# A change to a kernel

A Trainium2 kernel in Tile for eight cores. Each change is traced through the code before it is run; then its result is given, and at the end why.

## The inputs

From the reference program:

~~~python
kernel_name = 'mk_adaln_d1_jaxref_r8_9634cd'
~~~

The reference program's inputs, by name, type and shape, before any split over the cores:

~~~text
L0_attn_hidden_states: bfloat16 [4, 256, 256]
L0_attn_Wq: bfloat16 [256, 2048]
L0_attn_Wk: bfloat16 [256, 2048]
L0_attn_Wv: bfloat16 [256, 2048]
L0_attn_Wo: bfloat16 [2048, 256]
L0_ffn_w_gate: bfloat16 [1024, 256]
L0_ffn_w_up: bfloat16 [1024, 256]
L0_ffn_w_down: bfloat16 [256, 1024]
L0_c: bfloat16 [4, 256]
L0_wmod: bfloat16 [256, 1536]
~~~

## The kernel

This version passes the check below.

~~~python
import concourse.bass as bass
from concourse import mybir
from concourse.libnrt import (
    TRN2_NUM_CORES_PER_NODE,
    PhysicalAddress,
    get_dma_mask_from_physical,
    logical_to_physical_core_id,
)
BF = mybir.dt.bfloat16
F32 = mybir.dt.float32
U32 = mybir.dt.uint32
ALU = mybir.AluOpType
ACTF = mybir.ActivationFunctionType
AX = mybir.AxisListType
NEG = -1.0e30
ROOT_SCALE = 128.0 ** -0.25
EPS = 1e-5
ARMS = 4 * TRN2_NUM_CORES_PER_NODE
def input_shard_spec():
    pair = ("core_a", "core_b")
    return {
        "L0_attn_hidden_states": (pair, None, None),
        "L0_c": (pair, None),
        "L0_attn_Wq": (None, "hbm"),
        "L0_attn_Wk": (None, "hbm"),
        "L0_attn_Wv": (None, "hbm"),
        "L0_attn_Wo": ("hbm", None),
        "L0_ffn_w_gate": (pair + ("hbm",), None),
        "L0_ffn_w_up": (pair + ("hbm",), None),
        "L0_ffn_w_down": (None, pair + ("hbm",)),
    }
WARM, KEEP = 6, 4
ORDER = """Bp3 Bp1 Be3A Vp0 Be1A Bp0 Ve0D Bp7 Be0D Bp6 Be7A Sp00 Be6D Bp4 Bp5 X000 Be4A X100 Sp03 E000 Be5D Vp2 E100 Bp2
X003 Ve2A X103 Sp12 R00 Be2D Vp3 E003 N000G E103 Sp02 X012 N100G Vp1 X112 Ve3A X102 Fp E112 X002 Sp01 Tp00 R03
E102 Fe N003G Sp11 E002 Xo Te00 Mp Fs N103G X001 E012 R02 Mr Ms X101 N002G E001 Tp03 Mg Sp13 E101 N102G Te03 Gp
X013 Ve1A Op03 R01 Tp02 X113 Ge N001G Op00 X111 Sp10 E113 Te02 N101G X010 Oe00A H4 E013 Oe03D Tp01 X110 Wp00
E010 H0 Op02 R13 Te01 Wp03 E110 R12 N013G X011 Op01 Oe02A N112D R10 N113G Oe01A N012D Wp02 N010D E011 Tp12 N110D
H6 Wp01 E111 Te12 Tp13 H7 Pa Op12 R11 Te13 Tp10 Ps Oe12A H3 N011D Op13 N111D Te10 H2 Tp11 Oe13A Op10 Te11 H5
Wp13 Oe10A Op11 H1 Wp12 Oe11A Wp11 Rw rp Wp10 Rp D"""
def kernel(tc, ins, outs):
    nc = tc.nc
    x, c = ins["L0_attn_hidden_states"], ins["L0_c"]
    wq, wk, wv, wo = (ins["L0_attn_W" + k] for k in "qkvo")
    wg, wu, wd, wmod = ins["L0_ffn_w_gate"], ins["L0_ffn_w_up"], ins["L0_ffn_w_down"], ins["L0_wmod"]
    out = outs[0]
    PE, ACT, DVE, POOL = (mybir.EngineType.PE, mybir.EngineType.Activation, mybir.EngineType.DVE,
                          mybir.EngineType.Pool)
    with (
        tc.sbuf_pool(name="sb", bufs=1) as sb,
        tc.sbuf_pool(name="wk", bufs=8) as wkp,
        tc.psum_pool(name="ps3", bufs=3) as ps3,
        tc.psum_pool(name="ps", bufs=2) as ps,
        tc.psum_pool(name="ps1", bufs=1) as ps1,
    ):
        def psum(tag, shape, dt=F32):
            pool = {"acc": ps1, "proj": ps3}.get(tag, ps)
            return pool.tile(shape, dt, tag=tag, name=tag)
        xt = sb.tile([128, 2, 256], BF, name="xt")
        nc.sync.dma_start(out=xt[:], in_=x[:, :, :].rearrange("b (t p) d -> p (b t) d", p=128))
        cT = sb.tile([128, 2, 1], BF, name="cT")
        with nc.allow_non_contiguous_dma(reason="tiny"):
            nc.scalar.dma_start(out=cT[:], in_=c[:, :].rearrange("b (k p) -> p k b", p=128))
        nc.scalar.preload_act_table_set("natural_log_exp_and_others")
        wm = sb.tile([128, 2, 1536], BF, name="wm")
        wmv = wmod[:, :].rearrange("(k p) f -> p k f", p=128)
        wqs = sb.tile([128, 2, 1024], BF, name="wqs")
        wks = sb.tile([128, 2, 1024], BF, name="wks")
        wvs = sb.tile([128, 2, 1024], BF, name="wvs")
        wos = sb.tile([128, 8, 256], BF, name="wos")
        wgn = sb.tile([128, 256], BF, name="wgn")
        wun = sb.tile([128, 256], BF, name="wun")
        wdn = sb.tile([128, 2, 128], BF, name="wdn")
        def load_w(dst, src, hh):
            s = slice(512 * hh, 512 * hh + 512)
            nc.sync.dma_start(out=dst[:, :, s], in_=src[:, s].rearrange("(k p) f -> p k f", p=128))
        nc.sync.dma_start(out=wm[:, :, 0:512], in_=wmv[:, :, 0:512])
        load_w(wks, wk, 0)
        load_w(wqs, wq, 0)
        load_w(wvs, wv, 0)
        load_w(wks, wk, 1)
        load_w(wqs, wq, 1)
        nc.sync.dma_start(out=wm[:, :, 512:1536], in_=wmv[:, :, 512:1536])
        load_w(wvs, wv, 1)
        nc.sync.dma_start(out=wos[:], in_=wo[:, :].rearrange("(h p) f -> p h f", p=128))
        nc.sync.dma_start(out=wgn[:], in_=wg[:, :])
        nc.sync.dma_start(out=wun[:], in_=wu[:, :])
        nc.sync.dma_start(out=wdn[:], in_=wd[:, :].rearrange("(k p) f -> p k f", p=128))
        zer = sb.tile([128, 512], BF, name="zer")
        epst = sb.tile([128, 1], F32, name="epst")
        ident = sb.tile([128, 128], BF, name="ident")
        every = sb.tile([128, 8, 256], BF, name="every")
        part = sb.tile([128, 256], BF, name="part")
        recv = sb.tile([128, 8, 256], BF, name="recv")
        fin = sb.tile([128, 256], BF, name="fin")
        wmine = sb.tile([128, 768], BF, name="wmine")
        wall = sb.tile([128, 8, 768], BF, name="wall")
        st = sb.tile([128, 2, 6], F32, name="st")
        mv = sb.tile([128, 2, 2], F32, name="mv")
        rs = sb.tile([128, 2], F32, name="rs")
        xh = sb.tile([128, 2, 256], BF, name="xh")
        with tc.manual_schedule(engines={POOL}):
            nc.gpsimd.memset(ident[:].bitcast(U32), 0)
            nc.gpsimd.affine_select(out=ident[:], in_=ident[:], pattern=[[-1, 128]], compare_op=ALU.not_equal,
                                    fill=1.0, base=0, channel_multiplier=1)
            pid_p = nc.gpsimd.partition_id()
            half_p = nc.gpsimd.snap(pid_p % 2)
            nc.gpsimd.memset(every[:].rearrange("p r d -> p (r d)").bitcast(U32), 0)
        def ln_rstd(out, var, nm):
            lv = sb.tile([128, var.shape[1]], F32, name=nm)
            nc.scalar.activation(lv[:], var, ACTF.Ln, bias=epst[:])
            nc.scalar.activation(out, lv[:], ACTF.Exp, scale=-0.5)
        es = sb.tile([128, 2], F32, name="es")
        sl = sb.tile([128, 2], F32, name="sl")
        shl = sb.tile([128, 2, 2], BF, name="shl")
        def mod_matmuls(j0, n):
            mp = psum("pt", [128, n, 2])
            for j in range(n):
                for k in range(2):
                    nc.tensor.matmul(mp[:, j, :], wm[:, k, 128 * (j0 + j):128 * (j0 + j) + 128], shl[:, k, :],
                                     start=(k == 0), stop=(k == 1))
            return mp
        def modulate(dst, tps, m):
            nc.vector.tensor_scalar(dst[:, 0, :], tps[0][:], m[:, 2:3], m[:, 0:1], ALU.mult, ALU.add)
            nc.scalar.activation(dst[:, 1, :], tps[1][:], ACTF.Identity, bias=m[:, 1:2], scale=m[:, 3:4])
        with tc.collective(replica_groups=[list(range(8))], shared_outs=[wall[:], recv[:], every[:]], sems=3) as cc:
            hT = sb.tile([128, 2, 256], BF, name="hT")
            m1 = sb.tile([128, 4], F32, name="m1")
            warm = psum("s", [128, 512])
            with tc.manual_schedule(engines={PE, DVE}):
                nc.vector.memset(zer[:].bitcast(U32), 0)
                nc.vector.memset(epst[:], EPS)
                pid = nc.vector.partition_id()
                half = nc.vector.snap(pid % 2)
                half_t = nc.tensor.snap(nc.tensor.partition_id() % 2)
                own_t = nc.tensor.snap(half_t * 128)
                oth_t = nc.tensor.snap(128 - half_t * 128)
                peer = nc.vector.snap(nc.s_assert_within(
                    pid + 1 - half * 2, 0, 7,
                    skip_runtime_bounds_check_because="p^1 of a core index below 8 is below 8") * 256)
                for _ in range(WARM):
                    nc.tensor.matmul(warm[:], zer[:, 0:128], zer[:], start=True, stop=True)
                for t in range(2):
                    nc.vector.bn_stats(st[:, t, :], xt[:, t, :])
                nc.scalar.activation(es[:], cT[:, :, 0], ACTF.Exp, scale=-1.0)
                nc.vector.tensor_scalar(es[:], es[:], 1.0, None, ALU.add)
                nc.vector.bn_aggr(mv[:, 0, :], st[:, 0, :])
                nc.vector.reciprocal(es[:], es[:])
                nc.vector.bn_aggr(mv[:, 1, :], st[:, 1, :])
                ln_rstd(rs[:], mv[:, :, 1], "lv1")
                nc.vector.tensor_mul(sl[:], es[:], cT[:, :, 0])
                nc.vector.tensor_scalar(xh[:, 0, :], xt[:, 0, :], mv[:, 0, 0:1], None, ALU.subtract)
                nc.vector.tensor_copy(shl[:, :, 0], sl[:])
                nc.vector.tensor_scalar(xh[:, 1, :], xt[:, 1, :], mv[:, 1, 0:1], None, ALU.subtract)
                nc.vector.tensor_sub(shl[:, :, 1], sl[:], shl[:, :, 0])
                mp = mod_matmuls(0, 4)
                dg = sb.tile([128, 2, 128], BF, name="dg")
                for t in range(2):
                    nc.vector.tensor_scalar(dg[:, t, :], ident[:], rs[:, t:t + 1], None, ALU.mult)
                tps = []
                for k in range(2):
                    tp = psum("proj", [128, 256])
                    for t, at in ((0, oth_t), (1, own_t)):
                        nc.tensor.matmul(tp[:, bass.ds(at, 128)], xh[:, t, 128 * k:128 * k + 128], dg[:, t, :],
                                         start=True, stop=True)
                    tps.append(tp)
                nc.vector.tensor_reduce(m1[:], mp[:], AX.X, ALU.add)
                nc.vector.tensor_scalar(m1[:, 2:4], m1[:, 2:4], 1.0, None, ALU.add)
                modulate(hT, tps, m1)
            mask = sb.tile([128, 2, 256], BF, name="mask")
            maskq = sb.tile([128, 2, 256], BF, name="maskq")
            nc.gpsimd.memset(mask[:].rearrange("p a b -> p (a b)").bitcast(U32), 0)
            for t in range(2):
                m = mask[:, t, :]
                nc.gpsimd.affine_select(out=m, in_=m, pattern=[[-1, 256]], compare_op=ALU.is_ge, fill=NEG,
                                        base=31 + 128 * t, channel_multiplier=1)
                nc.gpsimd.affine_select(out=m, in_=m, pattern=[[1, 256]], compare_op=ALU.is_ge, fill=NEG,
                                        base=31 - 128 * t, channel_multiplier=-1)
                nc.gpsimd.memset(mask[:, t, 0:16], 0.0)
            nc.gpsimd.memset(mask[0:16, 0, :], 0.0)
            mflat = mask[:].rearrange("p a b -> p (a b)")
            for i in range(2):
                for j in range(2):
                    a0 = 256 * (1 - i) + 128 * (1 - j)
                    a1 = 256 * i + 128 * j
                    nc.gpsimd.tensor_copy(maskq[:, i, 128 * j:128 * j + 128],
                                          mflat[:, bass.ds(half_p * (a1 - a0) + a0, 128)])
            x_own = sb.tile([128, 256], BF, name="x_own")
            nc.gpsimd.tensor_copy(x_own[:], xt[:].rearrange("p t d -> p (t d)")[:, bass.ds(half_p * 256, 256)])
            qk = sb.tile([128, 8, 512], BF, name="qk")
            v = sb.tile([128, 2, 1024], BF, name="v")
            wog = sb.tile([128, 8, 256], BF, name="wog")
            wdg = sb.tile([128, 8, 256], BF, name="wdg")
            st_s, st_P, st_pT, st_oT = {}, {}, {}, {}
            acc = {}
            tiles = {}
            def evac(engine, dst, src, scale=None):
                if engine == "A":
                    if scale is None:
                        nc.scalar.copy(dst, src)
                    else:
                        nc.scalar.activation(dst, src, ACTF.Copy, scale=scale)
                elif scale is None:
                    nc.vector.tensor_copy(dst, src)
                else:
                    nc.vector.tensor_scalar(dst, src, scale, None, ALU.mult)
            def Bp(h):
                p = tiles["B", h] = psum("proj", [128, 512])
                cols = slice(128 * h, 128 * h + 128)
                for w, dst in ((wks, p[:, 256:512]), (wqs, p[:, 0:256])):
                    for k in range(2):
                        nc.tensor.matmul(dst, w[:, k, cols], hT[:, k, :], start=(k == 0), stop=(k == 1))
            def Be(h, engine):
                evac(engine, qk[:, h, :], tiles["B", h][:], ROOT_SCALE)
            def Vp(i):
                hh, t = divmod(i, 2)
                p = tiles["V", i] = psum("proj", [128, 512])
                for k in range(2):
                    nc.tensor.matmul(p[:], hT[:, k, 128 * t:128 * t + 128], wvs[:, k, 512 * hh:512 * hh + 512],
                                     start=(k == 0), stop=(k == 1))
            def Ve(i, engine):
                hh, t = divmod(i, 2)
                evac(engine, v[:, t, 512 * hh:512 * hh + 512], tiles["V", i][:])
            def Sp(ph, q):
                s = tiles["S", ph, q] = psum("s", [128, 2, 256])
                for j in range(2):
                    h = 2 * q + j
                    nc.tensor.matmul(s[:, j, :], qk[:, h, 128 * ph:128 * ph + 128], qk[:, h, 256:512],
                                     start=True, stop=True)
                for nm, shape, dt in (("nm", [128, 2], F32), ("sm", [128, 2], F32), ("ri", [128, 2], F32),
                                      ("neg", [128, 2, 256], F32),
                                      ("P", [128, 2, 256], BF), ("Pn", [128, 2, 256], BF)):
                    tiles[nm, ph, q] = wkp.tile(shape, dt, name=nm)
            def X(j, ph, q):
                nc.vector.tensor_tensor_reduce(tiles["neg", ph, q][:, j, :], tiles["S", ph, q][:, j, :],
                                               maskq[:, ph, :], -1.0, 3.0e38, ALU.add, ALU.min,
                                               tiles["nm", ph, q][:, j:j + 1])
            def E(j, ph, q):
                nc.scalar.activation(tiles["P", ph, q][:, j, :], tiles["neg", ph, q][:, j, :], ACTF.Exp,
                                     bias=tiles["nm", ph, q][:, j:j + 1], scale=-1.0,
                                     accum_out=tiles["sm", ph, q][:, j:j + 1])
            def R(ph, q):
                nc.vector.reciprocal(tiles["ri", ph, q][:], tiles["sm", ph, q][:])
            def N(j, ph, q, engine):
                P, Pn, ri = (tiles[nm, ph, q] for nm in ("P", "Pn", "ri"))
                if engine == "G":
                    nc.gpsimd.tensor_tensor(Pn[:, j, :], P[:, j, :], ri[:, j:j + 1].to_broadcast([128, 256]), ALU.mult)
                else:
                    nc.vector.tensor_scalar(Pn[:, j, :], P[:, j, :], ri[:, j:j + 1], None, ALU.mult)
            def Tp(ph, q):
                tp = tiles["T", ph, q] = psum("pt", [128, 2, 2, 128], BF)
                for j in range(2):
                    for k in range(2):
                        nc.tensor.transpose(tp[:, j, k, :], tiles["Pn", ph, q][:, j, 128 * k:128 * k + 128], ident[:])
            def Te(ph, q):
                pT = tiles["pT", ph, q] = wkp.tile([128, 2, 2, 128], BF, name="pT")
                nc.vector.tensor_copy(pT[:].bitcast(U32), tiles["T", ph, q][:].bitcast(U32))
            def Op(ph, q):
                o = tiles["O", ph, q] = psum("proj", [128, 2, 128])
                for j in range(2):
                    h = 2 * q + j
                    for k in range(2):
                        nc.tensor.matmul(o[:, j, :], v[:, k, 128 * h:128 * h + 128], tiles["pT", ph, q][:, j, k, :],
                                         start=(k == 0), stop=(k == 1))
            def Oe(ph, q, engine):
                oT = tiles["oT", ph, q] = wkp.tile([128, 2, 128], BF, name="oT")
                evac(engine, oT[:], tiles["O", ph, q][:])
            def Xo():
                acc[1] = psum("proj", [128, 1, 256])
                nc.tensor.matmul(acc[1][:, 0, :], ident[:], x_own[:], start=True, stop=False, skip_group_check=True)
            def Wp(ph, q, first=False, last=False):
                if ph == 0 and first:
                    acc[0] = psum("acc", [128, 1, 256])
                w = wog if ph else wos
                for j in range(2):
                    nc.tensor.matmul(acc[ph][:, 0, :], tiles["oT", ph, q][:, j, :], w[:, 2 * q + j, :],
                                     start=(ph == 0 and first and j == 0), stop=(last and j == 1),
                                     skip_group_check=True)
            def Pa():
                nc.vector.tensor_tensor(part[:], acc[0][:, 0, :], grow[:, 0:256], ALU.mult)
            def Ps():
                sent["part"] = cc.remote_dma_broadcast_einops(recv[:], part[:], remote_sem=cc.sems[1],
                                                              repeat="R p f -> S p R f")
            sent = {}
            msc = sb.tile([128, 4], F32, name="msc")
            grow = sb.tile([128, 512], BF, name="grow")
            gc = sb.tile([128, 2, 2, 1], BF, name="gc")
            m2 = sb.tile([128, 8], F32, name="m2")
            def Mp():
                tiles["M"] = mod_matmuls(4, 8)
            def Mr():
                nc.vector.tensor_reduce(m2[:], tiles["M"][:], AX.X, ALU.add)
            def Mg():
                g_in = m2[:].rearrange("p (a b) -> p a b", b=2)[:, 0:4:3, :]
                gt = sb.tile([128, 2, 2], F32, name="gt")
                gs = sb.tile([128, 2, 2], F32, name="gs")
                nc.vector.tensor_scalar(gt[:], g_in, 0.25, -0.25, ALU.max, ALU.add)
                nc.vector.tensor_scalar(gs[:], g_in, 0.0, 0.5, ALU.is_ge, ALU.mult)
                nc.vector.tensor_add(gt[:], gt[:], gs[:])
                nc.vector.scalar_tensor_tensor(gc[:, :, :, 0], g_in, -0.25, gt[:], ALU.min, ALU.add)
            def Ms():
                nc.gpsimd.tensor_copy(msc[:, 0:2], m2[:, 2:4])
                nc.gpsimd.tensor_scalar(msc[:, 2:4], m2[:, 4:6], 1.0, None, ALU.add)
            def Gp():
                gp = tiles["G"] = psum("pt", [128, 512])
                for i in range(4):
                    nc.tensor.matmul(gp[:, 128 * i:128 * i + 128], gc[:, i // 2, i % 2, :].to_broadcast([128, 128]),
                                     ident[:], start=True, stop=True)
            def Ge():
                nc.scalar.copy(grow[:], tiles["G"][:])
            def H(h):
                nc.gpsimd.tensor_tensor(wog[:, h, :], wos[:, h, :], grow[:, 0:256], ALU.mult)
            def Rw():
                cc.wait_inc(cc.sems[1], sent["part"], acquire=[recv[:]])
            def rp():
                tiles["rp"] = sb.tile([128, 256], BF, name="rp")
                nc.vector.tensor_copy(tiles["rp"][:], recv[:].rearrange("p r d -> p (r d)")[:, bass.ds(peer, 256)])
            def Rp(last=False):
                nc.tensor.matmul(acc[1][:, 0, :], ident[:], tiles["rp"][:], start=False, stop=last,
                                 skip_group_check=True)
            def Fp():
                tp = tiles["F"] = psum("pt", [128, 768], BF)
                for i, (src, k) in enumerate(((wgn, 0), (wgn, 1), (wun, 0), (wun, 1))):
                    nc.tensor.transpose(tp[:, 128 * i:128 * i + 128], src[:, 128 * k:128 * k + 128], ident[:])
                for k in range(2):
                    nc.tensor.transpose(tp[:, 512 + 128 * k:640 + 128 * k], wdn[:, k, :], ident[:])
            def Fe():
                nc.vector.tensor_copy(wmine[:].bitcast(U32), tiles["F"][:].bitcast(U32))
            def Fs():
                sent["w"] = cc.remote_dma_broadcast_einops(wall[:], wmine[:], remote_sem=cc.sems[0],
                                                           repeat="R p f -> S p R f")
            def D():
                cc.wait_inc(cc.sems[0], sent["w"], acquire=[wall[:]])
                for r in range(4):
                    nc.gpsimd.tensor_tensor(wdg[:, 2 * r:2 * r + 2, :], wall[:, 2 * r:2 * r + 2, 512:768],
                                            grow[:, None, 256:512].to_broadcast([128, 2, 256]), ALU.mult)
            stages = dict(Bp=Bp, Be=Be, Vp=Vp, Ve=Ve, Sp=Sp, X=X, E=E, R=R, N=N, Tp=Tp, Te=Te, Op=Op, Oe=Oe, Xo=Xo, Wp=Wp,
                          Pa=Pa, Ps=Ps, Mp=Mp, Mr=Mr, Mg=Mg, Ms=Ms, Gp=Gp, Ge=Ge, H=H, Rw=Rw, rp=rp, Rp=Rp, Fp=Fp, Fe=Fe,
                          Fs=Fs, D=D)
            order = ORDER.split()
            sums = ([i for i in order if i.startswith("Wp0")], [i for i in order if i.startswith("Wp1") or i == "Rp"])
            with tc.manual_schedule(engines={PE, POOL, DVE, ACT}):
                for item in order:
                    name = item.rstrip("ADG0123456789") or item
                    rest = item[len(name):]
                    args = [int(ch) if ch.isdigit() else ch for ch in rest]
                    kw = {}
                    if name == "Wp":
                        seq = sums[args[0]]
                        kw = dict(first=item == seq[0], last=item == seq[-1])
                    elif name == "Rp":
                        kw = dict(last=item == sums[1][-1])
                    stages[name](*args, **kw)
                x2 = acc[1]
                warm2 = psum("s", [128, 512])
                for _ in range(KEEP):
                    nc.tensor.matmul(warm2[:], zer[:, 0:128], zer[:], start=True, stop=True)
                st2 = sb.tile([128, 6], F32, name="st2")
                mv2 = sb.tile([128, 2], F32, name="mv2")
                rs2 = sb.tile([128, 1], F32, name="rs2")
                nc.vector.bn_stats(st2[:], x2[:, 0, :])
                nc.vector.bn_aggr(mv2[:], st2[:])
                ln_rstd(rs2[:], mv2[:, 1:2], "lv2")
                silu_first = sb.tile([128, 1], F32, name="silu_first")
                nc.scalar.activation(silu_first[:], rs2[:], ACTF.Silu)
                h2 = sb.tile([128, 256], BF, name="h2")
                nc.vector.tensor_scalar(h2[:], x2[:, 0, :], mv2[:, 0:1], None, ALU.subtract)
                dg2 = sb.tile([128, 128], BF, name="dg2")
                nc.vector.tensor_scalar(dg2[:], ident[:], rs2[:], None, ALU.mult)
                h2T = sb.tile([128, 2, 128], BF, name="h2T")
                tps = []
                for k in range(2):
                    tp = psum("pt", [128, 128])
                    nc.tensor.matmul(tp[:], h2[:, 128 * k:128 * k + 128], dg2[:], start=True, stop=True)
                    tps.append(tp)
                nc.tensor.matmul(warm2[:], zer[:, 0:128], zer[:], start=True, stop=True)
                for k in range(2):
                    nc.vector.tensor_scalar(h2T[:, k, :], tps[k][:], msc[:, 2 + k:3 + k], msc[:, k:k + 1],
                                            ALU.mult, ALU.add)
                gd = sb.tile([128, 8, 128], BF, name="gd")
                sgs = []
                def ffn_in(tag, q, off):
                    p = psum(tag, [128, 2, 128])
                    for i in range(2):
                        for k in range(2):
                            nc.tensor.matmul(p[:, i, :], wall[:, 2 * q + i, off + 128 * k:off + 128 * k + 128],
                                             h2T[:, k, :], start=(k == 0), stop=(k == 1))
                    return p
                def ffn_gate(q):
                    p = ffn_in("s", q, 0)
                    sg = wkp.tile([128, 2, 128], BF, name="sg")
                    nc.scalar.activation(sg[:], p[:], ACTF.Silu)
                    sgs.append(sg)
                def ffn_up(q):
                    p = ffn_in("proj" if q < 3 else "pt", q, 256)
                    nc.vector.tensor_tensor(gd[:, 2 * q:2 * q + 2, :], sgs[q][:], p[:], ALU.mult)
                for item in "g0 g1 u0 g2 u1 g3 u2 u3".split():
                    (ffn_gate if item[0] == "g" else ffn_up)(int(item[1]))
                for hb in range(8):
                    nc.tensor.matmul(x2[:, 0, :], gd[:, hb, :], wdg[:, hb, :], start=False, stop=(hb == 7),
                                     skip_group_check=True)
            nc.vector.tensor_copy(fin[:], x2[:, 0, :])
            for arm in tc.SwitchCoreId([POOL], n=ARMS):
                rank = arm.logical % 8
                src = int(arm) % TRN2_NUM_CORES_PER_NODE
                dst = logical_to_physical_core_id(arm.logical - rank, arm.node_id_4, trn_type="TRN2")
                pa = PhysicalAddress.from_phys(dst)
                engines = get_dma_mask_from_physical(src, dst)
                cc.remote_dma(every[:, rank, :], fin[:], remote_sem=cc.sems[2], pid=pa.pnc, routing_id=pa.rid,
                              dma_engine_mask=engines)
                if rank == 0:
                    total = sum(
                        bin(get_dma_mask_from_physical(
                            logical_to_physical_core_id(arm.logical + r, arm.node_id_4, trn_type="TRN2"), dst)).count("1")
                        for r in range(8))
                    cc.wait_inc(cc.sems[2], total, acquire=[every[:]])
        nc.sync.dma_start(out=out[:, :, :].flatten_outer_dims().rearrange("(r p) f -> p r f", r=8, p=128), in_=every[:])
~~~

## The check

Each version is built for the chip and then run in the instruction-level simulator with its race detector on. The run must end, and the outputs must be finite and agree with the reference within bounds. A version can fail by a data race, a semaphore race, a deadlock, NaN or inf, wrong values, a read of memory that it has not written, or a refusal by the build. The simulator fills memory that was never written with NaN and refuses most reads of bytes that still belong to an earlier tile. Tile gives a tile its slot at its first write; tiles of one tag take their slots in the order in which the code first writes them, while other ready work may be reordered; a deadlock over slots is found when the kernel is built. The race detector takes semaphore waits and drains, with what follows from them, as order. Queue order serves between TensorE's matmuls and transposes, except in the row-tile case below; on another engine it does not order a compute instruction's write after an earlier compute instruction's read, whatever the distance. It also counts as data races, when nothing orders them, two engines on one PSUM bank and 32-partition quadrant, reads included; two matmuls from different row tiles of one tiling mode into one bank and quadrant; and two Pool instructions in which different Q7 cores both read or both write the same 16 partitions, the cores being counted from each operand's start partition. A wait on an engine's compute instruction covers its earlier compute instructions. Most reads of SBUF or PSUM bytes last written under another tensor's name are refused, padding included.

## Change 1, to the kernel above

~~~diff
--- before.py
+++ after.py
@@ -30,13 +30,13 @@
         "L0_ffn_w_down": (None, pair + ("hbm",)),
     }
 WARM, KEEP = 6, 4
-ORDER = """Bp3 Bp1 Be3A Vp0 Be1A Bp0 Ve0D Bp7 Be0D Bp6 Be7A Sp00 Be6D Bp4 Bp5 X000 Be4A X100 Sp03 E000 Be5D Vp2 E100 Bp2
-X003 Ve2A X103 Sp12 R00 Be2D Vp3 E003 N000G E103 Sp02 X012 N100G Vp1 X112 Ve3A X102 Fp E112 X002 Sp01 Tp00 R03
-E102 Fe N003G Sp11 E002 Xo Te00 Mp Fs N103G X001 E012 R02 Mr Ms X101 N002G E001 Tp03 Mg Sp13 E101 N102G Te03 Gp
-X013 Ve1A Op03 R01 Tp02 X113 Ge N001G Op00 X111 Sp10 E113 Te02 N101G X010 Oe00A H4 E013 Oe03D Tp01 X110 Wp00
-E010 H0 Op02 R13 Te01 Wp03 E110 R12 N013G X011 Op01 Oe02A N112D R10 N113G Oe01A N012D Wp02 N010D E011 Tp12 N110D
-H6 Wp01 E111 Te12 Tp13 H7 Pa Op12 R11 Te13 Tp10 Ps Oe12A H3 N011D Op13 N111D Te10 H2 Tp11 Oe13A Op10 Te11 H5
-Wp13 Oe10A Op11 H1 Wp12 Oe11A Wp11 Rw rp Wp10 Rp D"""
+ORDER = """Bp2 Bp3 Be2A Bp1 Be3A Bp0 Be1A Sp01 Sp11 Be0A X101 Bp4 X001 Bp6 E101 X111 Sp00 E001 Be6D Bp7 E111 Mp R01 X100
+N001G Be7A Bp5 X000 E100 Mr Ms N101G Vp3 Mg E000 Be5D Sp03 Tp01 Ve3A X103 Gp Be4A Vp1 X003 R00 E103 Te01 Sp12
+N100G N000D Ge Fp X112 Vp2 X012 E003 H1 Fe E112 Sp02 Tp00 H4 R03 X102 Ve2A Vp0 Te00 N103G E102 Xo X002 Ve1A Fs
+Ve0D H5 Sp13 E002 N003D H3 Op00 X113 E012 Tp03 R02 Op01 N102D N002G Oe00A R12 Te03 E113 Wp00 N112G X011 Tp02
+Oe01A X013 Op03 E011 N012G Wp01 Te02 Sp10 Oe03A R11 H6 Op02 E013 N111D Wp03 X110 Tp12 N011G Oe02A R13 X010 E110
+Wp02 Te12 N013G Tp11 E010 Pa Op12 N113G Te11 Oe12A R10 Ps Op11 H7 N110D N010D Tp13 Oe11A Tp10 H2 Te13 Wp12 Te10
+Op13 H0 Op10 Oe13A Wp11 Oe10A Wp13 Rw rp Wp10 Rp D"""
 def kernel(tc, ins, outs):
     nc = tc.nc
     x, c = ins["L0_attn_hidden_states"], ins["L0_c"]
~~~

### Trace

1. The diff has one hunk: the string `ORDER` is replaced. It changes the issue sequence of the stages on PE, ACT, DVE and POOL. It touches the PSUM tags "proj" (3 slots), "s" (2), "pt" (2) and "acc" (1), the work tags of `wkp` (8 slots each), the engine letter of some `Be`, `Ve`, `N` and `Oe` items, and the places of `Fs`, `Ps`, `Rw` and `D`. No shape, index or pool changes.

2. Is any item missing or doubled? `Bp` gives 2 3 1 0 4 6 7 5 and `Be` gives 2 3 1 0 6 7 5 4. `Vp` gives 3 1 2 0, and `Ve` gives 3 2 1 0. `Sp` runs 01 11 00 03 12 02 13 10. `X` has 101 001 111 100 000 103 003 112 012 102 002 113 011 013 110 010, which is 16. `E` has the same 16. `N` has 001 101 100 000 103 003 102 002 112 012 111 011 013 113 110 010, also 16. `R`, `Tp`, `Te`, `Op`, `Oe` and `Wp` have eight each. `H` has 1 4 5 3 6 7 2 0. The single items Mp Mr Ms Mg Gp Ge Fp Fe Xo Fs Pa Ps Rw rp Rp D all occur. Complete.

3. Does every score read written `qk`? `Sp01` and `Sp11` read heads 2 and 3; `Be2A` and `Be3A` stand before them. `Sp00` reads heads 0 and 1, after `Be1A` and `Be0A`. `Sp03` reads heads 6 and 7, after `Be6D` and `Be7A`. `Sp12` reads heads 4 and 5; `Be5D` and `Be4A` both come earlier in the second line. Producers precede.

4. Softmax chain per pair, by place. Pair (0,1): X101 X001, E101 E001, R01, N001G N101G, Tp01. Pair (1,1): X111 and E111 are early, X011 and E011 late, then R11, N111D, N011G, Tp11; the reciprocal reads both columns of `sm` only after E011. Pair (0,0): E100 E000, R00, N100G N000D, Tp00. Pair (0,3): E103 E003, R03, N103G N003D, Tp03. Pair (1,2): E112 E012, R12, N112G N012G, Tp12. Pair (0,2): E102 E002, R02, N102D N002G, Tp02. Pair (1,3): E113 E013, R13, N013G N113G, Tp13. Pair (1,0): E110 E010, R10, N110D N010D, Tp10. No half of `Pn` or `sm` is read unwritten.

5. The tail of each pair. `Op00` and `Op01` need heads 0 to 3 of `v`, which `Ve1A` and `Ve0D` write just before. `Op03`, `Op02` and later need also `Ve3A` and `Ve2A`, earlier still. Each `Te` precedes its `Op`, each `Oe` its `Wp`; the closest is "Oe10A Wp13 Rw rp Wp10". `Wp12` needs H4 and H5, `Wp11` H3 and H2, `Wp13` H6 and H7, `Wp10` H1 and H0; the last is H0, in the seventh line before all of Wp11, Wp13 and Wp10.

6. Accumulation flags. `sums[0]` is Wp00 Wp01 Wp03 Wp02, so Wp00 creates `acc[0]` with start and Wp02 stops; `Pa` follows Wp02. `sums[1]` is Wp12 Wp11 Wp13 Wp10 Rp; `Xo` opens `acc[1]` before Wp12, and the rest use `start=False`. The Trainium skill says a later start in the same bank and quadrant would clear the bits; does any other tile sit in that bank? `acc[1]` is live until `fin` is copied, so its "proj" slot is not given away.

7. "proj" slots. Bp2 joins two hT transposes that `modulate` reads first. The tightest points: at `Vp3` the live tiles are Bp4 and Bp5 (Be7A is past), so Vp3 is the third. Be5D, Ve3A and Be4A then free all three. At `Xo`, Vp1 and Vp0 are live (Ve2A came before Vp0), making three; Ve1A and Ve0D follow with no new "proj" tile between. `Op00` and `Op01` with Xo make three; Oe00A and Oe01A precede `Op03`. Oe03A precedes Op02, Oe02A Op12, Oe12A Op11, Oe11A Op13. `Op13`, `Op10` and Xo make three, and both are evacuated before `u0`. It fits.

8. "s" slots, the most suspicious: `X011` is delayed to the fourth line, so Sp11 pins one of two slots. Can the rest run through the other slot? Sp00 comes after X101 and X001. Sp03 comes after X100 and X000. Sp12 comes after X103 and X003. Sp02 comes after X112 and X012. Sp13 comes after X102 and X002. Sp10 comes after X113, X011 and X013. Each tile is fully read before the next first write, provided a free slot is taken out of rotation. The long-lived Xo beside many `Op` tiles in "proj" already needs such allocation, so the pin is no deadlock.

9. "pt" slots. Mp is read by Mr before Tp01. Tp01 and Gp are two; Te01 and Ge both precede Fp. Fe precedes Tp00, Te00 precedes Tp03, Te03 Tp02, Te02 Tp12, Te12 Tp11, Te11 Tp13. Tp13 and Tp10 are two, then Te13 and Te10. It fits. The work tags have at most eight tiles for eight slots, so none is recycled.

10. Modulation order: Mp, Mr, then Ms on Pool and Mg on DVE, both after Mr. Mg precedes Gp, Gp precedes Ge, and Ge precedes H1, Pa and D. Fe precedes Fs. All hold. `Mp` moved earlier only waits for the second `wm` load, which depends on no compute.

11. Engine legality of changed letters: `G` goes only to `N`, whose operands `P`, `Pn` and `ri` are SBUF, so Pool never meets PSUM, which the Trainium skill forbids it. `D` and `A` evacuations are both existing forms. All Pool operands start at partition 0, so each Q7 core keeps to its own partitions.

12. Collectives: sends and waits keep the sequence Fs, Ps, Rw, D, on semaphores 0 and 1 with one wait each. `part` is written by Pa before Ps; `recv` is read by rp after Rw.

13. Weighing: every producer precedes its consumer in one linear order, so in-order engines cannot form a cycle, and slot counts hold. The riskiest place is the pinned Sp11 tile, closed by X011 and X013 standing before Sp10. Only summation order of the output projection changes, which is rounding. The forecast is a pass.

Verdict before the run: it passes the check (chance of passing: 94 in 100).

### Result

The version passed the check.

## Why change 1 passed

A near version deadlocked:

~~~text
concourse.bass_interp.DeadlockException: Deadlock detected!
Tile s_319 (needed by I-320, InstMatmult from kernel.py::227) is waiting for a slot of tag 's' (without tag= or offset=, a tile's tag is its name) of pool 'ps' (bufs=2); all of that tag's slots are held by s_284, s_308.
If the tiles on a line above must be live at the same time, raise bufs= for their tag or give some of them another tag.
Core 0, ins I-321, InstMatmult from kernel.py::227 deadlocked waiting for instruction I-320, InstMatmult from kernel.py::227 to start in instruction I-321
[cut]
~~~

From that version to this one:

~~~diff
--- before.py
+++ after.py
@@ -31,11 +31,11 @@
     }
 WARM, KEEP = 6, 4
-ORDER = """Bp2 Bp3 Be2A Bp1 Be3A Bp0 Be1A Sp01 Sp11 Be0A X001 Bp7 X111 Bp5 E001 X101 Sp10 E111 Be7D Sp00 Bp4 Be5A X000 E101
-Mp X100 X010 Be4A Vp2 Mr Ms Mg E010 Bp6 Ve2D E000 Gp Xo Sp02 R01 E100 X011 N101G Vp3 X102 Be6A X002 N001G Fp
-E102 R00 Ve3D N000G Sp03 E002 Vp1 Fe N100G Ge Vp0 X103 Ve1A Fs X003 H2 Tp00 Sp13 R02 E103 Te00 Tp01 N002G E003
-N102D Te01 H7 Ve0A Tp02 R03 X013 E011 N103G Te02 Op01 X113 Op00 E013 H6 N003D Sp12 R11 Oe00A X110 Tp03 N111G
-Oe01A X112 Wp00 E110 Op02 Te03 N011G Wp01 E113 X012 Op03 H3 R10 Oe02A Tp11 N110D Oe03A R13 Wp02 N010G Te11 E012
-Wp03 N113D Op11 E112 N013G Pa Tp10 Oe11A R12 Ps H0 Te10 Tp13 Wp11 N112D N012D Op10 H1 Te13 Tp12 Oe10A H4 Op13
-Te12 Wp10 Oe13A H5 Op12 Wp13 Oe12A Rw rp Wp12 Rp D"""
+ORDER = """Bp2 Bp3 Be2A Bp1 Be3A Bp0 Be1A Sp01 Sp11 Be0A X101 Bp4 X001 Bp6 E101 X111 Sp00 E001 Be6D Bp7 E111 Mp R01 X100
+N001G Be7A Bp5 X000 E100 Mr Ms N101G Vp3 Mg E000 Be5D Sp03 Tp01 Ve3A X103 Gp Be4A Vp1 X003 R00 E103 Te01 Sp12
+N100G N000D Ge Fp X112 Vp2 X012 E003 H1 Fe E112 Sp02 Tp00 H4 R03 X102 Ve2A Vp0 Te00 N103G E102 Xo X002 Ve1A Fs
+Ve0D H5 Sp13 E002 N003D H3 Op00 X113 E012 Tp03 R02 Op01 N102D N002G Oe00A R12 Te03 E113 Wp00 N112G X011 Tp02
+Oe01A X013 Op03 E011 N012G Wp01 Te02 Sp10 Oe03A R11 H6 Op02 E013 N111D Wp03 X110 Tp12 N011G Oe02A R13 X010 E110
+Wp02 Te12 N013G Tp11 E010 Pa Op12 N113G Te11 Oe12A R10 Ps Op11 H7 N110D N010D Tp13 Oe11A Tp10 H2 Te13 Wp12 Te10
+Op13 H0 Op10 Oe13A Wp11 Oe10A Wp13 Rw rp Wp10 Rp D"""
 def kernel(tc, ins, outs):
     nc = tc.nc
~~~

The place most easily broken is tag "s": `ps` has `bufs=2`, and a score tile keeps its slot until both of its `X` stages have read it. Here Sp11 is half read by X111 and stays live until X011, so one slot is pinned and the score tiles first written between X111 and X011 must pass through the other. `X101 Bp4 X001 Bp6 E101 X111 Sp00` empties Sp01 before Sp00 is written. X100 and X000 precede Sp03, X103 and X003 precede Sp12, X112 and X012 precede Sp02, X102 and X002 precede Sp13. X113, X011 and X013 all precede Sp10.

The near version has `X101 Sp10 E111 Be7D Sp00 Bp4 Be5A X000`. Sp10 takes the slot that Sp01 left while Sp11 still waits for X011. Sp00 then needs a third slot, but X010 comes after X000, which needs Sp00; X110 and X011 come later still. PE and DVE keep the written order under `manual_schedule`, so the wait closes.

The message names s_284 and s_308 as holders and s_319 as waiting; these are Sp11, Sp10 and Sp00: line 227 is the matmul in `Sp`, and Sp00 is the first score tile in that order to find both slots held. The deciding rule is the code's `bufs=2` together with the message's slot wait.

On a chip. No chip run of this version is shown, and a pass in the simulator leaves that open.

The trace in hindsight. Step 8 decided it: it found the pinned Sp11 tile and placed every later `Sp` after the reads of the tile it replaces, which is what the near version breaks.

Step 1 is false about `Ve` and about the places of `Rw` and `D`: Ve0D, Ve1A, Ve2A and Ve3A keep their letters, and both orders end in "Rw rp Wp10 Rp D". Neither slip bears on the result.

Step 5 is false in "the closest is": Oe13A stands three items before Wp13, while Oe10A stands four before Wp10. Both pairs are in order. It is also false in "and later need also": Op11 and Op10 read only heads 0 to 3, so they do not need Ve3A or Ve2A.

Step 13 is false in "Only summation order of the output projection changes": engines change too, for example Be0D becomes Be0A and N000G becomes N000D.

Step 8 left one point to inference, a free slot "taken out of rotation"; the pass settles it for this order.

To carry over. When a reordering splits the two reads of a PSUM tile far apart, count the tag's live tiles at each new first write, and check that the reads freeing a slot come earlier in the written order than anything depending on the new tile.
